# A change to a kernel

A Trainium2 kernel in Tile. Each change is traced through the code before it is run; then its result is given, and at the end why.

## The inputs

From the reference program:

~~~python
kernel_name = 'mk_adaln_ffn_d2_seqx_r4_dd6d52'
~~~

The reference program's inputs, by name, type and shape:

~~~text
x: float32 [128, 64, 1024]
cond_128: float32 [128, 128]
fside_S_0: float32 [64]
L0_cond_W0: float32 [128, 128]
L0_cond_b0: float32 [128]
L0_cond_W1: float32 [128, 128]
L0_cond_b1: float32 [128]
L0_cond_W2: float32 [128, 8]
L0_cond_b2: float32 [8]
L0_cond_weight: float32 [8, 64, 64, 1]
L0_cond_bias_k: float32 [8, 64]
L0_ffn_A: float32 [1024, 128]
L0_ffn_B: float32 [1024, 128]
L0_ffn_bias: float32 [1024]
L1_cond_weight: float32 [64, 16, 9]
L1_cond_c_weight: float32 [64, 128]
L1_ffn_W_up: float32 [1024, 1024]
L1_ffn_gate_w: float32 [4, 1024]
L1_ffn_expert_bias: float32 [4]
L1_ffn_lora_A: float32 [4, 8, 1024]
L1_ffn_lora_B: float32 [4, 1024, 8]
~~~

## The kernel

This version passes the check below.

~~~python
from contextlib import ExitStack
import numpy as np
import concourse.bass as bass
import concourse.tile as tile
from concourse import mybir
from concourse.masks import make_identity
from concourse._compat import with_exitstack
F32 = mybir.dt.float32
AF = mybir.ActivationFunctionType
ALU = mybir.AluOpType
AX = mybir.AxisListType
PSUM = bass.MemoryType.PSUM
P = 128
NB, CH, L = 128, 64, 1024
NPAIR = NB // 2
GP = 2
NG = NPAIR // GP
NC = L // P
Q = 8
GC = 16
NGC = CH // GC
BG = 2 * NGC
PAD = 4
E, R = 4, 8
ER = E * R
GL = E + ER
HC = NC // 2
H = P // 2
N = 512
GT = 64
NX = 3
NBD = 3
FIRST = 4
PLAIN = 2
PK = tuple(np.cumsum([0, P, P, 1, 1, P, 8, 8, CH, CH, E]).tolist())
@with_exitstack
def block(ctx: ExitStack, tc: tile.TileContext, a: dict, out: bass.AP):
    nc = tc.nc
    const = ctx.enter_context(tc.tile_pool(name="const", bufs=1))
    xpool = ctx.enter_context(tc.tile_pool(name="xpool", bufs=8))
    xtp = ctx.enter_context(tc.tile_pool(name="xtp", bufs=3))
    ps = ctx.enter_context(tc.tile_pool(name="ps", bufs=4, space=PSUM))
    psb = ctx.enter_context(tc.tile_pool(name="psb", bufs=1, space=PSUM))
    xbp = ctx.enter_context(tc.tile_pool(name="xbp", bufs=2))
    x1d = ctx.enter_context(tc.tile_pool(name="x1d", bufs=NX, space=bass.MemoryType.DRAM))
    bcp = ctx.enter_context(tc.tile_pool(name="bcp", bufs=3))
    z0p = ctx.enter_context(tc.tile_pool(name="z0p", bufs=2))
    cvp = ctx.enter_context(tc.tile_pool(name="cvp", bufs=1))
    ytp = ctx.enter_context(tc.tile_pool(name="ytp", bufs=2))
    sp = ctx.enter_context(tc.tile_pool(name="sp", bufs=2))
    sums = ctx.enter_context(tc.tile_pool(name="sums", bufs=1))
    tmp = ctx.enter_context(tc.tile_pool(name="tmp", bufs=1))
    dram = ctx.enter_context(tc.tile_pool(name="dram", bufs=1, space=bass.MemoryType.DRAM))
    ET = mybir.EngineType
    ctx.enter_context(tc.manual_schedule(engines={ET.PE, ET.Pool, ET.SP, ET.Activation, ET.DVE}))
    def bank(name):
        return ps.tile([P, 512], F32, tag="bank", name=name)
    def loaded(name, shape, src=None, tag=None, eng=nc.sync):
        t = const.tile(shape, F32, tag=tag or name, name=name)
        eng.dma_start(t, a[name] if src is None else src)
        return t
    ident = const.tile([P, P], F32, name="ident")
    make_identity(nc, ident)
    xs, xts, bds, aggbs, ctxs = {}, {}, {}, {}, {}
    def load_x(pr, eng=nc.gpsimd):
        xts[pr] = xtp.tile([P, NC, P], F32, tag="xt", name=f"xt{pr}")
        xs[pr] = xpool.tile([P, L], F32, tag="x", name=f"x{pr}")
        eng.dma_start(xts[pr], a["xt"][pr])
        eng.dma_start(xs[pr], a["x"][pr])
    BD = []
    for i in range(NBD):
        t = const.tile([P, GP, 2, CH], F32, name=f"bd{i}")
        nc.vector.memset(t, 0.0)
        BD.append(t)
    pk = const.tile([P, PK[-1]], F32, name="pk")
    nc.sync.dma_start(pk[:, : PK[4]], a["pk"][:, : PK[4]])
    nc.sync.dma_start(pk[:, PK[4] :], a["pk"][:, PK[4] :])
    condT, w0, b0, b1, w1, w2, b2, cwT, fs, ebias = (pk[:, f:t] for f, t in zip(PK, PK[1:]))
    warm = const.tile([P, 1], F32, name="warm")
    nc.vector.memset(warm, 0.0)
    nc.scalar.activation(warm, warm, AF.Gelu)
    bk = loaded("bias_k", [8, CH])
    bt = loaded("B", [P, NC, P])
    load_x(0, nc.sync)
    at = loaded("AT", [P, L])
    wk = loaded("wk", [P, 8, 2, CH], eng=nc.scalar)
    W, W12 = {}, []
    def load_w(name, eng):
        W[name] = const.tile([P, HC, N], F32, name=f"w{name}")
        eng.dma_start(W[name], a[f"w{name}"])
    def load_w12(eng):
        for h in range(2):
            W12.append(tmp.tile([P, HC // 2, N], F32, tag=f"tmp{h}", name=f"w12_{h}"))
            eng.dma_start(W12[h], a["w12"][:, h * HC // 2 : (h + 1) * HC // 2])
    def w_sum(name, x, y):
        W[name] = const.tile([P, HC, N], F32, name=f"w{name}")
        if "12" not in (x, y):
            nc.vector.tensor_tensor(W[name], W[x], W[y], ALU.subtract)
            return
        for h in range(2):
            part = slice(h * HC // 2, (h + 1) * HC // 2)
            u, w = (W12[h] if n == "12" else W[n][:, part] for n in (x, y))
            nc.vector.tensor_tensor(W[name][:, part], u, w, ALU.subtract)
    X = []
    for i in range(NX):
        t = cvp.tile([P, BG, P + 1], F32, tag=f"X{i}", name=f"X{i}")
        nc.gpsimd.memset(t[0 : P // 2, :, 0:1], 0.0)
        nc.gpsimd.memset(t[P // 2 : P, :, P : P + 1], 0.0)
        X.append(t)
    att = const.tile([P, 4, 32], F32, name="att")
    nc.gpsimd.memset(att, 0.0)
    ones = const.tile([P, P], F32, name="ones")
    nc.gpsimd.memset(ones, 1.0)
    rank = const.tile([P, E], F32, name="rank")
    for e in range(E):
        nc.gpsimd.memset(rank[:, e : e + 1], float(E - e))
    sel = const.tile([P, FIRST, CH, 2], F32, name="sel")
    nc.vector.tensor_copy(
        sel,
        ident[:, : 2 * FIRST].rearrange("p (t b) -> p t b", b=2).unsqueeze(2).to_broadcast([P, FIRST, CH, 2]),
    )
    fold = const.tile([P, GL], F32, name="fold")
    nc.vector.tensor_tensor(fold, ident[:, :GL], ident[:, GT : GT + GL], ALU.add)
    aggd = dram.tile([NB, CH, CH], F32, name="aggd")
    ctxd = dram.tile([NB, CH], F32, name="ctxd")
    aggbd = dram.tile([NB, CH], F32, name="aggbd")
    def load_cond(g):
        if g * GP >= FIRST:
            bds[g] = BD[g % NBD]
            for b in range(2):
                nc.sync.dma_start(
                    bds[g].rearrange("(r two) t b o -> two r t b o", two=2)[b, :, :, b, :],
                    aggd.rearrange("(t two) r o -> two r t o", two=2)[b, :, g * GP : (g + 1) * GP],
                )
            load_rows(g, aggbs, aggbd, "ab")
        load_rows(g, ctxs, ctxd, "cx")
    def load_rows(g, tiles, src, tag):
        tiles[g] = bcp.tile([P, GP, 2, CH], F32, tag=tag, name=f"{tag}{g}")
        nc.sync.dma_start(
            tiles[g].rearrange("p t b o -> p (t b o)"),
            src[2 * g * GP : 2 * (g + 1) * GP].rearrange("b o -> (b o)").unsqueeze(0).partition_broadcast(P),
        )
    def mlp(w, h, b, name):
        p = bank(f"p{name}")
        nc.tensor.matmul(p[:, :NB], w, h, start=True, stop=True)
        o = const.tile([P, NB], F32, tag=name, name=name)
        nc.scalar.activation(o, p[:, :NB], AF.Gelu, bias=b)
        return o
    def spare(j, name):
        return psb.tile([P, N], F32, tag=f"pb{j}", name=name)
    def busy(p, n):
        for _ in range(n):
            nc.tensor.matmul(p[:, :P], ident, ident, start=True, stop=True)
    def condition():
        idle = spare(0, "idle")
        busy(idle, 3)
        h = mlp(w0, condT, b0, "h0")
        busy(idle, 1)
        h = mlp(w1, h, b1, "h1")
        busy(idle, 1)
        p = bank("plogit")
        nc.tensor.matmul(p[:, :8], h, w2, start=True, stop=True)
        lg = const.tile([P, 8], F32, name="lg0")
        nc.vector.tensor_tensor(lg, p[:, :8], b2, ALU.add)
        nmx = const.tile([P, 1], F32, name="nmx")
        nc.vector.tensor_reduce(nmx, lg, AX.X, ALU.max, negate=True)
        ex = const.tile([P, 8], F32, name="ex")
        nc.scalar.activation(ex, lg, AF.Exp, bias=nmx)
        context_all()
        b_row(range(3))
        sm = const.tile([P, 1], F32, name="sm")
        nc.vector.tensor_reduce(sm, ex, AX.X, ALU.add)
        rs = const.tile([P, 1], F32, name="rs")
        nc.vector.reciprocal(rs, sm)
        nc.vector.tensor_scalar(att[:, :, :8], ex.unsqueeze(1).to_broadcast([P, 4, 8]), rs, None, ALU.mult)
    def turn_att():
        p = bank("pattT")
        nc.tensor.transpose(p[:, :P], att.rearrange("p j k -> p (j k)"), ident)
        nc.scalar.copy(attT, p[:, :P])
    def b_row(chunks):
        if 0 in chunks:
            sums_of_b.append(spare(2, "pbs8"))
        for c in chunks:
            nc.tensor.matmul(sums_of_b[0][:8, :P], ones[:, :8], bt[:, c], start=c == 0, stop=c == NC - 1)
        if NC - 1 in chunks:
            nc.scalar.copy(bs8, sums_of_b[0][:8, :P])
    def b_column():
        p = spare(3, "pbsum")
        nc.tensor.matmul(p[:, :1], bs8[:1, :], ones[:1, :1], start=True, stop=True)
        nc.scalar.copy(bsum, p[:, :1])
    attx, bdx, mv = {}, {}, {}
    def own_att(pr):
        p = bank(f"pattx{pr}")
        nc.tensor.matmul(p[:, :8], sel[:, pr].rearrange("p o b -> p (o b)"), att[:, 0, :8], start=True, stop=True)
        attx[pr] = const.tile([P, 8], F32, name=f"attx{pr}")
        nc.vector.tensor_copy(attx[pr], p[:, :8])
    def own_bias(pr):
        mv[pr] = const.tile([8, 2, CH], F32, name=f"mv{pr}")
        for b in range(2):
            nc.scalar.activation(mv[pr][:, b], bk, AF.Copy, scale=attT[:8, 2 * pr + b : 2 * pr + b + 1])
    def own_bd(pr):
        bdx[pr] = const.tile([P, 2, CH], F32, name=f"bdx{pr}")
        for k in range(8):
            w = attx[pr][:, k : k + 1]
            if k == 0:
                nc.vector.tensor_scalar(bdx[pr], wk[:, k], w, None, ALU.mult)
            else:
                nc.vector.scalar_tensor_tensor(bdx[pr], wk[:, k], w, bdx[pr], ALU.mult, ALU.add)
    bs8 = const.tile([8, P], F32, name="bs8")
    attT = const.tile([P, NB], F32, name="attT")
    bsum = const.tile([P, 1], F32, name="bsum")
    def context_all():
        p = spare(1, "pctx")
        nc.tensor.matmul(p[:, :CH], condT, cwT, start=True, stop=True)
        o = const.tile([NB, CH], F32, name="ctx")
        nc.vector.tensor_tensor(o, p[:, :CH], fs, ALU.add)
        nc.sync.dma_start(ctxd, o)
    def agg_b_all():
        p = bank("paggb")
        nc.tensor.matmul(p[:, :CH], attT[:8, :], bk, start=True, stop=True)
        o = const.tile([NB, CH], F32, name="aggb")
        nc.scalar.copy(o, p[:, :CH])
        aggs.append((aggbd, o))
    aggs = []
    def agg_all():
        first = ytp.tile([NB, 4, 512], F32, tag="yt", name="agg0")
        second = [xpool.tile([NB, 2, 512], F32, tag="x", name=f"agg1{j}") for j in range(2)]
        to = aggd.rearrange("b i o -> b (i o)").rearrange("b (j h n) -> h b j n", j=4, h=2)
        aggs.extend([(to[0], first), (to[1][:, :2], second[0]), (to[1][:, 2:], second[1])])
        for h in range(2):
            ps4 = [spare(j, f"pagg{h}_{j}") for j in range(4)]
            for j in range(4):
                rows = slice(32 * j, 32 * (j + 1))
                nc.tensor.matmul(ps4[j], attT[rows, :], wa[rows, h], start=True, stop=True)
            for j in range(4):
                to = second[j // 2][:, j % 2] if h else first[:, j]
                if j % 2:
                    nc.scalar.copy(to, ps4[j])
                else:
                    nc.vector.tensor_copy(to, ps4[j])
            yield
    def agg_out():
        for to, agg in aggs:
            nc.sync.dma_start(to, agg)
    xbs, z0s, yts, opened, sums_of_b = {}, {}, {}, {}, []
    diffs, pms, m2s, pcs = {}, {}, {}, {}
    def layer0_in(pr):
        xt = xts.pop(pr)
        pxb = bank(f"pxb{pr}")
        for c in range(NC):
            nc.tensor.matmul(pxb[:, :P], xt[:, c, :], bt[:, c, :], start=(c == 0), stop=(c == NC - 1))
        xb = xbp.tile([P, P], F32, tag="xb", name=f"xb{pr}")
        nc.scalar.copy(xb, pxb[:, :P])
        xbs[pr] = xb
    def layer0_mix(pr):
        g, t = pr // GP, pr % GP
        own = pr < FIRST
        pz = bank(f"pz{pr}")
        bd = bdx[pr] if own else bds[g][:, t]
        nc.tensor.matmul(pz[:, :P], xbs.pop(pr), bd.rearrange("p b o -> p (b o)"), start=True, stop=not own)
        z0 = z0p.tile([P, P], F32, tag="z0", name=f"z0_{pr}")
        to = z0.rearrange("k (o b) -> k b o", b=2)
        pzv = pz[:, :P].rearrange("k (b o) -> k b o", b=2)
        if own:
            nc.tensor.matmul(pz[:, :P], bs8, mv[pr].rearrange("k b o -> k (b o)"), start=False, stop=True)
            nc.scalar.copy(to, pzv)
        else:
            nc.vector.scalar_tensor_tensor(to, aggbs[g][:, t], bsum, pzv, ALU.mult, ALU.add)
        z0s[pr] = z0
    def layer0_out(pr, then=None):
        x, z0 = xs[pr], z0s.pop(pr)
        xt = X[pr % NX]
        d = x1d.tile([Q, P, P], F32, tag="x1d", name=f"x1d{pr}")
        dv = d.rearrange("q (c g) m -> (q c) g m", g=BG)
        h = P // 2
        for hf in range(2):
            cols = slice(hf * 512, (hf + 1) * 512)
            qs = slice(hf * Q // 2, (hf + 1) * Q // 2)
            pd = bank(f"pd{pr}_{hf}")
            nc.tensor.matmul(pd, z0, at[:, cols], start=True, stop=True)
            nc.vector.tensor_tensor(x[:, cols], pd, x[:, cols], ALU.add)
            nc.sync.dma_start(
                d[qs].rearrange("q r m -> r q m"), x[:, cols].rearrange("r (q m) -> r q m", m=P)
            )
        if then:
            then()
        nc.sync.dma_start(xt[h:, :, :P], dv[:h])
        nc.sync.dma_start(xt[:h, :, 1 : P + 1], dv[h:])
    def blocks(pr, b, g, first):
        skip = first // 2
        run = X[pr % NX][:, 2 * g + b, skip : skip + P]
        return run.rearrange("p (m two) -> p two m", two=2)[:, first - skip]
    def by_group(v):
        return v.rearrange("m (g q o) -> m g q o", g=NGC, q=Q)
    def context(pr, b, rows=slice(0, P)):
        v = ctxs[pr // GP][rows, pr % GP, b].rearrange("m (g o) -> m g o", g=NGC)
        return v.unsqueeze(2).to_broadcast([v.shape[0], NGC, Q, GC])
    def differences(pr):
        xt = X[pr % NX]
        diffs[pr] = tmp.tile([P, BG, 2, H], F32, tag=f"tmp{pr % 2}", name=f"df{pr}")
        at_even, at_odd, after = (
            xt[:, :, s : s + P].rearrange("p g (m two) -> p g m two", two=2)[:, :, :, i]
            for s, i in ((0, 0), (0, 1), (1, 1))
        )
        nc.gpsimd.tensor_tensor(diffs[pr][:, :, 0], at_even, at_odd, ALU.subtract)
        nc.gpsimd.tensor_tensor(diffs[pr][:, :, 1], after, at_odd, ALU.subtract)
    def shared_in(pr):
        pm = bank(f"pm{pr}")
        for g in range(NGC):
            for b in range(2):
                nc.tensor.matmul(
                    pm[b * H : (b + 1) * H, g * P : (g + 1) * P],
                    blocks(pr, b, g, 1),
                    wsum[:, g],
                    start=True,
                    stop=True,
                )
        pms[pr] = pm
    def shared_out(pr):
        pm = pms.pop(pr)
        m2 = const.tile([P, 2, 512], F32, tag=("wk", "wa")[pr % 2], name=f"m2_{pr}")
        for b in range(2):
            half = slice(b * H, (b + 1) * H)
            nc.vector.tensor_tensor(by_group(m2[half, b]), by_group(pm[half]), context(pr, b, half), ALU.add)
        for b in range(2):
            half, other = slice(b * H, (b + 1) * H), slice((1 - b) * H, (2 - b) * H)
            nc.scalar.copy(m2[other, b], m2[half, b])
        m2s[pr] = m2
    def conv_in(pr, b):
        pc = pcs[pr, b] = bank(f"pc{pr}_{b}")
        for g in range(NGC):
            cols = slice(g * P, (g + 1) * P)
            if pr < PLAIN:
                for s in range(2):
                    for o in range(2):
                        nc.tensor.matmul(
                            pc[o * H : (o + 1) * H, cols],
                            blocks(pr, b, g, o + s),
                            ws[:, g, s],
                            start=(s == 0),
                            stop=(s == 1),
                        )
            else:
                for o in range(2):
                    nc.tensor.matmul(
                        pc[o * H : (o + 1) * H, cols],
                        diffs[pr][:, 2 * g + b, o],
                        ws[:, g, o],
                        start=True,
                        stop=True,
                    )
    def conv_out(pr, b):
        if pr % 2 == 0 and b == 0:
            yts[pr // 2] = ytp.tile([P, 2, Q, P], F32, tag="yt", name=f"yt{pr // 2}")
        yt = yts[pr // 2][:, pr % 2]
        nc.vector.tensor_tensor(
            yt.rearrange("m q (o g two) -> m two g q o", two=2, g=NGC)[:, b],
            by_group(pcs.pop((pr, b))),
            context(pr, b) if pr < PLAIN else by_group(m2s[pr][:, b]),
            ALU.add,
        )
    def conv(pr):
        for b in range(2):
            conv_in(pr, b)
            conv_out(pr, b)
    def product(to, yt, w, first=True):
        for c in range(HC):
            nc.tensor.matmul(
                to, yt[:, c], w[:, c], start=first and c == 0, stop=c == HC - 1, skip_group_check=not first
            )
    def halves(d):
        yt = yts[d]
        return [[yt[:, t, h * HC : (h + 1) * HC] for h in range(2)] for t in range(2)]
    def ffn_a(d):
        opened[d] = [psb.tile([P, N], F32, tag=f"pb{i}", name=f"pb{i}_{d}") for i in range(4)]
        product(opened[d][0], halves(d)[0][0], W["11"])
        v = sums.tile([P, N], F32, tag="v", name=f"v{d}")
        nc.scalar.copy(v, opened[d][0])
        return v
    def ffn_sums(d):
        (a0, a1), (b0, b1) = halves(d)
        s = [sums.tile([P, HC, P], F32, tag=f"s{i}", name=f"s{i}_{d}") for i in range(4)]
        nc.gpsimd.tensor_tensor(s[0], b0, b1, ALU.add)
        nc.gpsimd.tensor_tensor(s[1], s[0], a0, ALU.subtract)
        nc.gpsimd.tensor_tensor(s[2], a0, b0, ALU.subtract)
        nc.gpsimd.tensor_tensor(s[3], a1, s[1], ALU.subtract)
        return s
    def gate_in(d):
        yt = yts[d]
        pg = bank(f"pg{d}")
        for c in range(NC):
            rows = slice(c % 2 * GT, (c % 2 + 1) * GT)
            nc.tensor.matmul(
                pg[rows, : 2 * P].rearrange("m (t r) -> m t r", t=2),
                gl[:, c, :],
                yt[:, :, c],
                start=c < 2,
                stop=c >= NC - 2,
            )
        zg = sp.tile([P, 2, P], F32, tag="zg", name=f"zg{d}")
        nc.scalar.copy(zg.rearrange("p t r -> p (t r)"), pg[:, : 2 * P])
        return zg
    def gate(d, zg):
        pt = bank(f"pgt{d}")
        for t in range(2):
            nc.tensor.matmul(pt[:, t * GL : (t + 1) * GL], zg[:, t], fold, start=True, stop=True)
        pv = pt[:, : 2 * GL].rearrange("p (t c) -> p t c", t=2)
        lg = sp.tile([P, 2, E], F32, tag="lg", name=f"lg{d}")
        nc.vector.tensor_tensor(lg, pv[:, :, :E], ebias.unsqueeze(1).to_broadcast([P, 2, E]), ALU.add)
        mx = sp.tile([P, 2], F32, tag="mx", name=f"mx{d}")
        nc.vector.tensor_reduce(mx, lg, AX.X, ALU.max)
        sc = sp.tile([P, 2, E], F32, tag="sc", name=f"sc{d}")
        nc.vector.tensor_tensor(sc, lg, mx.unsqueeze(2).to_broadcast([P, 2, E]), ALU.is_equal)
        nc.vector.tensor_tensor(sc, sc, rank.unsqueeze(1).to_broadcast([P, 2, E]), ALU.mult)
        ms = sp.tile([P, 2], F32, tag="ms", name=f"ms{d}")
        nc.vector.tensor_reduce(ms, sc, AX.X, ALU.max)
        oh = sp.tile([P, 2, E], F32, tag="oh", name=f"oh{d}")
        nc.vector.tensor_tensor(oh, sc, ms.unsqueeze(2).to_broadcast([P, 2, E]), ALU.is_equal)
        zm = sp.tile([P, 2, 2, E, R], F32, tag="zm", name=f"zm{d}")
        for h in range(2):
            nc.vector.tensor_tensor(
                zm[:, :, h],
                pv[:, :, E:].rearrange("p t (e r) -> p t e r", e=E),
                oh.unsqueeze(3).to_broadcast([P, 2, E, R]),
                ALU.mult,
            )
        return zm
    def turn(d, zm):
        p = bank(f"pzt{d}")
        nc.tensor.transpose(p[:, :P], zm.rearrange("p t h e r -> p (t h e r)"), ident)
        zt = sp.tile([P, P], F32, tag="zt", name=f"zt{d}")
        nc.scalar.copy(zt, p[:, :P])
        return zt
    def ffn(d, v, s):
        (a0, a1), (b0, b1) = halves(d)
        p = opened.pop(d)
        xa, xb = xs.pop(2 * d), xs.pop(2 * d + 1)
        lo, hi = slice(0, N), slice(N, L)
        if d:
            product(p[0], a1, W["21"], False)
        zg = gate_in(d)
        if 2 * d + 2 < NPAIR:
            shared_in(2 * d + 2)
            shared_out(2 * d + 2)
        product(p[1], s[1], W["T2"])
        u2 = sums.tile([P, N], F32, tag="u2", name=f"u2_{d}")
        nc.vector.tensor_tensor(u2, p[1], v, ALU.add)
        zm = gate(d, zg)
        product(p[2], s[2], W["T3"])
        u3 = sums.tile([P, N], F32, tag="u3", name=f"u3_{d}")
        nc.vector.tensor_tensor(u3, p[2], u2, ALU.add)
        nc.gpsimd.tensor_tensor(xa[:, hi], xa[:, hi], u2, ALU.add)
        nc.gpsimd.tensor_tensor(xb[:, lo], xb[:, lo], u2, ALU.add)
        nc.gpsimd.tensor_tensor(xb[:, hi], xb[:, hi], u3, ALU.add)
        product(p[3], s[0], W["T1"])
        zt = turn(d, zm)
        nc.vector.tensor_tensor(xb[:, hi], p[3], xb[:, hi], ALU.add)
        product(p[2], b1, W["-T4"], False)
        product(p[3], s[3], W["22"], False)
        del yts[d]
        last = bank(f"pl{d}")
        for j, to in enumerate((p[0], p[3], p[2], last)):
            rows = slice(j * ER, (j + 1) * ER)
            nc.tensor.matmul(to, zt[rows, :], lb[rows, :], start=j == 3, stop=True, skip_group_check=j < 3)
        for x, cols, part in ((xa, lo, p[0]), (xa, hi, p[3]), (xb, lo, p[2]), (xb, hi, last)):
            nc.vector.tensor_tensor(x[:, cols], part, x[:, cols], ALU.add)
            if part is p[3]:
                nc.sync.dma_start(out[2 * d], xa)
        nc.sync.dma_start(out[2 * d + 1], xb)
    def add_fbias(pr, eng):
        eng.tensor_tensor(xs[pr], xs[pr], fbias, ALU.add)
    def layer0(pr):
        layer0_in(pr)
        layer0_mix(pr)
        layer0_out(pr)
    def between(d, A, B, a, b):
        ahead = A < NPAIR
        conv_in(a, 0)
        conv_in(a, 1)
        shared_in(b)
        conv_out(a, 0)
        conv_out(a, 1)
        if ahead:
            layer0_in(A)
        shared_out(b)
        if ahead:
            layer0_in(B)
            layer0_mix(A)
        conv_in(b, 0)
        conv_in(b, 1)
        conv_out(b, 0)
        conv_out(b, 1)
        if ahead:
            layer0_out(A)
            layer0_mix(B)
        v = ffn_a(d)
        if ahead:
            layer0_out(B)
        return v
    condition()
    fbias = loaded("ffn_bias", [P, L], a["ffn_bias"].unsqueeze(0).partition_broadcast(P), eng=nc.scalar)
    xts[1] = xtp.tile([P, NC, P], F32, tag="xt", name="xt1")
    nc.scalar.dma_start(xts[1], a["xt"][1])
    wa = loaded("wa", [P, 2, 512], eng=nc.scalar)
    xs[1] = xpool.tile([P, L], F32, tag="x", name="x1")
    nc.scalar.dma_start(xs[1], a["x"][1])
    ws = loaded("ws", [P, NGC, 2, P], eng=nc.scalar)
    own_att(0)
    own_att(1)
    turn_att()
    b_row(range(3, NC))
    own_bias(0)
    layer0_in(0)
    own_bd(0)
    add_fbias(0, nc.vector)
    layer0_mix(0)
    b_column()
    agg_b_all()
    layer0_out(0, lambda: load_x(2, nc.sync))
    own_bd(1)
    add_fbias(1, nc.vector)
    own_bias(1)
    load_cond(0)
    load_w("11", nc.sync)
    add_fbias(2, nc.gpsimd)
    layer0_in(1)
    agg = agg_all()
    next(agg)
    layer0_mix(1)
    own_att(2)
    def rest():
        load_w("21", nc.sync)
        load_cond(1)
    layer0_out(1, rest)
    load_w12(nc.sync)
    load_w("22", nc.sync)
    load_x(3, nc.sync)
    gl = loaded("gl", [P, NC, GT])
    lb = loaded("lb", [P, N])
    add_fbias(3, nc.gpsimd)
    next(agg)
    own_bd(2)
    own_bias(2)
    conv(0)
    own_att(3)
    own_bd(3)
    own_bias(3)
    layer0(2)
    v = ffn_a(0)
    w_sum("T1", "12", "11")
    conv(1)
    w_sum("T2", "22", "T1")
    load_x(4)
    load_x(5)
    product(opened[0][0], halves(0)[0][1], W["21"], False)
    layer0(3)
    w_sum("T3", "22", "12")
    w_sum("-T4", "21", "T2")
    agg_out()
    wsum = const.tile([P, NGC, P], F32, tag="sel", name="wsum")
    nc.gpsimd.tensor_tensor(wsum, ws[:, :, 0], ws[:, :, 1], ALU.add)
    for d in range(NPAIR // 2):
        pairs = [pr for pr in (2 * d + 4, 2 * d + 5) if pr < NPAIR]
        more = 2 * d + 2 < NPAIR
        s = ffn_sums(d)
        if more:
            differences(2 * d + 2)
        if pairs:
            load_cond(d + 2)
        for pr in pairs:
            add_fbias(pr, nc.gpsimd)
        if more:
            differences(2 * d + 3)
        ffn(d, v, s)
        for pr in (2 * d + 6, 2 * d + 7):
            if pr < NPAIR:
                load_x(pr)
        if more:
            v = between(d + 1, 2 * d + 4, 2 * d + 5, 2 * d + 2, 2 * d + 3)
def _by_rows(v):
    v = v.reshape(2, NGC, GC, *v.shape[2:])
    return np.moveaxis(v, (2, 1, 0), (0, 1, 2)).reshape(P, *v.shape[3:])
def _by_channel(w, axis):
    return np.take(w, np.arange(CH).reshape(NGC, GC).T.ravel(), axis)
def _phased(w):
    return w.reshape(*w.shape[:-1], P, Q).swapaxes(-1, -2).reshape(w.shape)
def _rows(w):
    n = w.shape[0]
    return _phased(w).T.reshape(Q, P, n).transpose(1, 0, 2)
def _even_first(w):
    return np.concatenate([w[0::2], w[1::2]])
def _taps(w):
    ws = np.zeros((Q, GC, NGC, 2, Q, GC), w.dtype)
    for g in range(NGC):
        own = w[g * GC : (g + 1) * GC]
        for s in range(2):
            for p in range(Q):
                for q in range(Q):
                    k = Q * s + p - q
                    if 0 <= k < w.shape[2]:
                        ws[p, :, g, s, q, :] = own[:, :, k].T
    return ws.reshape(P, NGC, 2, P)
def kernel(**inputs):
    import concourse.bacc as bacc
    from concourse.bass_utils import run_bass_kernel_spmd
    i = {k: np.asarray(v) for k, v in inputs.items()}
    x = _phased(np.stack([_by_rows(i["x"][2 * t : 2 * t + 2]) for t in range(NPAIR)]))
    w = _by_channel(_by_channel(i["L0_cond_weight"][..., 0], 1), 2).transpose(2, 0, 1)[..., None]
    wup = _even_first(_phased(_rows(i["L1_ffn_W_up"])))
    lora_b = _phased(i["L1_ffn_lora_B"].transpose(0, 2, 1).reshape(ER, L))
    lora_a = i["L1_ffn_lora_A"].reshape(ER, L)
    arrays = {
        "x": x,
        "xt": x.reshape(NPAIR, P, NC, P).transpose(0, 3, 2, 1),
        "pk": np.concatenate(
            [
                i["cond_128"].T,
                i["L0_cond_W0"],
                i["L0_cond_b0"][:, None],
                i["L0_cond_b1"][:, None],
                i["L0_cond_W1"],
                i["L0_cond_W2"],
                np.tile(i["L0_cond_b2"], (P, 1)),
                i["L1_cond_c_weight"].T,
                np.tile(i["fside_S_0"], (P, 1)),
                np.tile(i["L1_ffn_expert_bias"], (P, 1)),
            ],
            1,
        ),
        "wk": np.stack(
            [np.pad(w, ((0, 0),) * 3 + ((b, 1 - b),)) for b in range(2)], 1
        ).reshape(P, 8, CH, 2).swapaxes(2, 3),
        "wa": np.pad(
            w[..., 0].swapaxes(0, 1).reshape(8, 4, 1024).swapaxes(0, 1), ((0, 0), (0, 24), (0, 0))
        ).reshape(P, 2, 512),
        "bias_k": _by_channel(i["L0_cond_bias_k"], 1),
        "AT": _phased(i["L0_ffn_A"].T),
        "B": _rows(i["L0_ffn_B"].T),
        "ffn_bias": _phased(i["L0_ffn_bias"]),
        "ws": _taps(i["L1_cond_weight"]),
        "gl": np.pad(
            _even_first(_rows(np.concatenate([i["L1_ffn_gate_w"], lora_a]))), ((0, 0), (0, 0), (0, GT - GL))
        ),
        **{
            f"w{h + 1}{k + 1}": wup[:, h * HC : (h + 1) * HC, k * N : (k + 1) * N]
            for h in range(2)
            for k in range(2)
        },
        "lb": np.concatenate([lora_b[:, :N], lora_b[:, N:]] * 2),
    }
    arrays = {k: np.ascontiguousarray(v) for k, v in arrays.items()}
    nc = bacc.Bacc("TRN2", target_bir_lowering=False, num_devices=1)
    aps = {
        k: nc.dram_tensor(f"in_{k}", v.shape, mybir.dt.from_np(v.dtype), kind="ExternalInput").ap()
        for k, v in arrays.items()
    }
    out = nc.dram_tensor("out", (NPAIR, P, L), F32, kind="ExternalOutput").ap()
    with tile.TileContext(nc) as tc:
        block(tc, aps, out)
    r = run_bass_kernel_spmd(nc, [{f"in_{k}": v for k, v in arrays.items()}], core_ids=[0])
    got = r.results[0]["out"].reshape(NPAIR, GC, NGC, 2, Q, P)
    return np.ascontiguousarray(got.transpose(0, 3, 2, 1, 5, 4)).reshape(NB, CH, L)
~~~

## The check

Each version is built for the chip and then run in the instruction-level simulator with its race detector on. The run must end, and the outputs must be finite and agree with the reference within bounds. A version can fail by a data race, a semaphore race, a deadlock, NaN or inf, wrong values, a read of memory that it has not written, or a refusal by the build. The simulator fills memory that was never written with NaN and refuses most reads of bytes that still belong to an earlier tile. Tile gives a tile its slot at its first write; tiles of one tag take their slots in the order in which the code first writes them, while other ready work may be reordered; a deadlock over slots is found when the kernel is built.

## Change 1, to the kernel above

~~~diff
--- before.py
+++ after.py
@@ -167,7 +167,6 @@
         ex = const.tile([P, 8], F32, name="ex")
         nc.scalar.activation(ex, lg, AF.Exp, bias=nmx)
         context_all()
-        b_row(range(3))
         sm = const.tile([P, 1], F32, name="sm")
         nc.vector.tensor_reduce(sm, ex, AX.X, ALU.add)
         rs = const.tile([P, 1], F32, name="rs")
@@ -177,13 +176,11 @@
         p = bank("pattT")
         nc.tensor.transpose(p[:, :P], att.rearrange("p j k -> p (j k)"), ident)
         nc.scalar.copy(attT, p[:, :P])
-    def b_row(chunks):
-        if 0 in chunks:
-            sums_of_b.append(spare(2, "pbs8"))
-        for c in chunks:
-            nc.tensor.matmul(sums_of_b[0][:8, :P], ones[:, :8], bt[:, c], start=c == 0, stop=c == NC - 1)
-        if NC - 1 in chunks:
-            nc.scalar.copy(bs8, sums_of_b[0][:8, :P])
+    def b_row():
+        p = spare(2, "pbs8")
+        for c in range(NC):
+            nc.tensor.matmul(p[:8, :P], ones[:, :8], bt[:, c], start=c == 0, stop=c == NC - 1)
+        nc.scalar.copy(bs8, p[:8, :P])
     def b_column():
         p = spare(3, "pbsum")
         nc.tensor.matmul(p[:, :1], bs8[:1, :], ones[:1, :1], start=True, stop=True)
@@ -242,7 +239,7 @@
     def agg_out():
         for to, agg in aggs:
             nc.sync.dma_start(to, agg)
-    xbs, z0s, yts, opened, sums_of_b = {}, {}, {}, {}, []
+    xbs, z0s, yts, opened = {}, {}, {}, {}
     diffs, pms, m2s, pcs = {}, {}, {}, {}
     def layer0_in(pr):
         xt = xts.pop(pr)
@@ -431,7 +428,7 @@
         zt = sp.tile([P, P], F32, tag="zt", name=f"zt{d}")
         nc.scalar.copy(zt, p[:, :P])
         return zt
-    def ffn(d, v, s):
+    def ffn(d, v, s, then=None):
         (a0, a1), (b0, b1) = halves(d)
         p = opened.pop(d)
         xa, xb = xs.pop(2 * d), xs.pop(2 * d + 1)
@@ -442,6 +439,8 @@
         if 2 * d + 2 < NPAIR:
             shared_in(2 * d + 2)
             shared_out(2 * d + 2)
+        if then:
+            then()
         product(p[1], s[1], W["T2"])
         u2 = sums.tile([P, N], F32, tag="u2", name=f"u2_{d}")
         nc.vector.tensor_tensor(u2, p[1], v, ALU.add)
@@ -505,60 +504,64 @@
     xs[1] = xpool.tile([P, L], F32, tag="x", name="x1")
     nc.scalar.dma_start(xs[1], a["x"][1])
     ws = loaded("ws", [P, NGC, 2, P], eng=nc.scalar)
+    load_x(2, nc.sync)
     own_att(0)
     own_att(1)
     turn_att()
-    b_row(range(3, NC))
     own_bias(0)
     layer0_in(0)
+    b_row()
     own_bd(0)
     add_fbias(0, nc.vector)
+    own_bd(1)
     layer0_mix(0)
+    load_w("11", nc.scalar)
     b_column()
     agg_b_all()
-    layer0_out(0, lambda: load_x(2, nc.sync))
-    own_bd(1)
-    add_fbias(1, nc.vector)
     own_bias(1)
     load_cond(0)
-    load_w("11", nc.sync)
+    layer0_out(0)
+    load_w12(nc.sync)
+    add_fbias(1, nc.vector)
     add_fbias(2, nc.gpsimd)
     layer0_in(1)
     agg = agg_all()
     next(agg)
     layer0_mix(1)
     own_att(2)
-    def rest():
-        load_w("21", nc.sync)
-        load_cond(1)
-    layer0_out(1, rest)
-    load_w12(nc.sync)
-    load_w("22", nc.sync)
+    own_att(3)
+    load_cond(1)
+    layer0_out(1, lambda: load_w("22", nc.sync))
+    load_w("21", nc.sync)
     load_x(3, nc.sync)
     gl = loaded("gl", [P, NC, GT])
     lb = loaded("lb", [P, N])
     add_fbias(3, nc.gpsimd)
+    wsum = const.tile([P, NGC, P], F32, tag="sel", name="wsum")
+    nc.gpsimd.tensor_tensor(wsum, ws[:, :, 0], ws[:, :, 1], ALU.add)
     next(agg)
     own_bd(2)
     own_bias(2)
+    layer0_in(2)
     conv(0)
-    own_att(3)
+    layer0_mix(2)
+    layer0_out(2)
+    w_sum("T1", "12", "11")
     own_bd(3)
     own_bias(3)
-    layer0(2)
     v = ffn_a(0)
-    w_sum("T1", "12", "11")
     conv(1)
-    w_sum("T2", "22", "T1")
     load_x(4)
     load_x(5)
+    layer0_in(3)
+    w_sum("T2", "22", "T1")
+    w_sum("T3", "22", "12")
     product(opened[0][0], halves(0)[0][1], W["21"], False)
-    layer0(3)
-    w_sum("T3", "22", "12")
+    layer0_mix(3)
     w_sum("-T4", "21", "T2")
-    agg_out()
-    wsum = const.tile([P, NGC, P], F32, tag="sel", name="wsum")
-    nc.gpsimd.tensor_tensor(wsum, ws[:, :, 0], ws[:, :, 1], ALU.add)
+    def fourth():
+        layer0_out(3)
+        agg_out()
     for d in range(NPAIR // 2):
         pairs = [pr for pr in (2 * d + 4, 2 * d + 5) if pr < NPAIR]
         more = 2 * d + 2 < NPAIR
@@ -569,9 +572,9 @@
             load_cond(d + 2)
         for pr in pairs:
             add_fbias(pr, nc.gpsimd)
+        ffn(d, v, s, None if d else fourth)
         if more:
             differences(2 * d + 3)
-        ffn(d, v, s)
         for pr in (2 * d + 6, 2 * d + 7):
             if pr < NPAIR:
                 load_x(pr)
~~~

### Trace

1. The hunks in the diff's order.
 - `condition()`: the call `b_row(range(3))` goes.
 - `b_row` becomes one accumulation of all eight chunks in `spare(2)` (tag `pb2`), copied to `bs8`; the list `sums_of_b` goes.
 - `ffn` gains `then`, called after `shared_out(2 * d + 2)` and before the `T2` product.
 - Start-up: `load_x(2, nc.sync)` moves up (tags `xt`, `x`). `b_row()` sits after `layer0_in(0)`, `own_bd(1)` comes before `layer0_mix(0)`, and `load_w("11")` goes onto the scalar queue. `load_cond(0)` and `load_cond(1)` come before their `layer0_out`; `load_w12`, `own_att(3)` and `wsum` (tag `sel`) come earlier. Layers 2 and 3 are split into in, mix and out.
 - `layer0_out(3)` and `agg_out()` are wrapped in `fourth()`, which writes `X[0]`, `aggd` and `aggbd`.
 - Loop: `ffn(d, v, s, None if d else fourth)` now precedes `differences(2 * d + 3)` (tag `tmp1`).

2. `b_row`. Is `bs8` written before its readers? The new body runs c = 0 with `start`, c = 1..6 with neither flag, and c = 7 with `stop`, all into partitions 0-7, columns 0-127 of `pb2`. Then `nc.scalar.copy(bs8, p[:8, :P])`. The readers are `layer0_mix(0)`, whose second matmul takes `bs8`, and `b_column`, which takes `bs8[:1, :]`. Both come after `b_row()` in the code. The operands `ones` and `bt` are filled in the setup. No other group is open in `pb2`, so no other group's start flag can clear its bits, and the split version's interleaving is simply gone. No use of `sums_of_b` remains. Closed by the position of `b_row()`.

3. The xt and x slots. `xt` has 3 buffers, first written xt0, xt1, xt2, xt3. The early `load_x(2)` takes the third slot without waiting. xt3 waits for `layer0_in(0)`, which is earlier on PE. xt4 waits for `layer0_in(1)`, and xt5 for `layer0_in(2)`, now before `conv(0)`. Tag `x` has 8 buffers: x0, x1, x2, x3, agg10, agg11, x4, x5 in order of first write, because the second `next(agg)` makes the first writes of agg10 and agg11 after `load_x(3)`. x6 needs one release among these, and x0's output DMA is inside `ffn(0)`, ahead of `load_x(6)`. No cycle appears here.

4. Does the early `wsum` take the `sel` slot too soon? The readers of `sel` are `own_att(0..3)`. In the new order `own_att(2)` and `own_att(3)` both precede `wsum = const.tile(... tag="sel" ...)`. Its inputs, the two halves of `ws`, come from the scalar-queue load. It is a GpSimd add with SBUF operands, which is legal. Closed by `own_att(3)` standing before `load_cond(1)`.

5. `own_bd(1)` needs `attx[1]` from `own_att(1)` and `wk`; both are there. `own_bias(1)` needs `attT` from `turn_att()`, which is earlier, and `layer0_mix(1)` reads `mv[1]` later. `own_bias(0)` still follows `turn_att()`. The tag `wk` is next taken by `m2_2` in `ffn(0)`, after `own_bd(3)`.

6. Weights. `w_sum("T1")` needs W12 and `W["11"]`; both are loaded earlier. `T2` needs `W["22"]`, issued in `layer0_out(1)`'s `then`, and T1. `T3` needs 22 and 12; `-T4` needs 21 and T2. All are defined in dictionary order. `tmp0` and `tmp1` pass from W12 to df2 and df3 after T3, which is before the loop. The scalar queue may issue a plain DMA. Closed.

7. `differences(2 * d + 3)`. On d = 0 it reads `X[3 % 3] = X[0]`, filled by `layer0_out(3)`, which is now inside `ffn(0)`. The difference was moved after `ffn`, so it still follows that write. `conv_in(3)` in `between` reads df3 afterwards. `shared_in(2)` reads `X[2]`, filled by `layer0_out(2)`. In a middle trip, d = 5, `differences(13)` follows `ffn(5)` and reads `X[1]`, filled in the previous `between`. On the last trip `more` is false. Closed.

8. `fourth()` also contains `agg_out()`. Who reads `aggd` and `aggbd`, and when? The only DMAs into them come from `for to, agg in aggs: nc.sync.dma_start(to, agg)`. `agg_b_all` and `agg_all` merely append to `aggs`. The readers are in `load_cond(g)` under `if g * GP >= FIRST`. With GP = 2 and FIRST = 4, g = 0 and g = 1 skip that branch, so the start-up calls touch only `ctxd`, which `context_all` has written. g = 2 gives 4 >= 4 and enters it.

9. Where is `load_cond(2)` called? Trip d = 0 has `pairs = [4, 5]`, so the body runs `ffn_sums(0)`, `differences(2)`, then `if pairs: load_cond(d + 2)`, which is `load_cond(2)`. Only afterwards comes `ffn(0, v, s, fourth)`, and inside it `fourth()` runs `agg_out()`. Before the change `agg_out()` stood ahead of the loop. Now `load_cond(2)` issues two DMAs from `aggd` into `BD[2]`, and one from `aggbd` through `load_rows(2, aggbs, aggbd, "ab")`, before any instruction has written either DRAM tile.

10. Could dependency tracking put the write first? Tile derives dependencies from the order in which accesses are written in the code. The earlier access is the read, so the later `agg_out()` writes become write-after-read and wait for it. The engines are also listed in `manual_schedule`, and reads and writes share the sync queue, read first. Nothing places the aggregate there earlier: `aggd = dram.tile(...)` only names the tile, and there is no initial fill. The pool is `bufs=1`, with no earlier tile of that tag holding valid data.

11. What follows from the read? The source bytes are NaN fill. `BD[2]` and `aggbs[2]` would then feed `layer0_mix(4)` and `layer0_mix(5)`, so pairs 4 and 5 would carry NaN if the read were let through. Trips d >= 1 read after `agg_out()` and are sound. Whether the read is refused as such or surfaces later as NaN depends on the checker; the unwritten read comes first in either case.

12. Remaining place: `layer0_out(3)` inside `ffn(0)`. It takes two banks after `pg0` and `pm2` have been drained by the scalar copy into zg and by `shared_out(2)`. z0 for pair 3 is already made by `layer0_mix(3)`. Writing `X[0]` follows `conv(0)`'s reads in order. No fault here.

13. Weighing: slots, weights, `bs8`, `wsum` and `differences` all hold. The one fault is certain on every schedule: `load_cond(2)` reads `aggd` and `aggbd` on trip 0 ahead of their only writer. The forecast is a read of memory never written. NaN in the output is the next possibility, and a build-time cycle, from a read of a tile whose first write comes later on the same queue, is a lesser one.

Verdict before the run: it reads memory that it has not written, or goes out of bounds (chance of passing: 3 in 100).

### Result

The version produced NaN or inf.

~~~text
NonfiniteError: aggd_151 has 8192 nan elements, 100%
~~~

## Trying a fix

Steps 8 and 9 found it. The 8192 elements of `aggd_151`, all NaN, are 64 × 2 × 64, one of the two `BD[2]` loads in `load_cond(2)`. `agg_out()` must precede the loop; that also cures the `aggbd` read, and `layer0_out(3)` stays in `fourth`.

~~~diff
--- before.py
+++ after.py
@@ -560,7 +560,7 @@
     layer0_mix(3)
     w_sum("-T4", "21", "T2")
+    agg_out()
     def fourth():
         layer0_out(3)
-        agg_out()
     for d in range(NPAIR // 2):
         pairs = [pr for pr in (2 * d + 4, 2 * d + 5) if pr < NPAIR]
~~~

All DMAs into `aggd` and `aggbd` now stand before `load_cond(2)` in the code, so its reads wait for written data. Their sources are complete after the second `next(agg)`, so the sync queue waits for nothing later. The slots of agg0, agg10 and agg11 are released no later than before. The remaining risk is a second fault in the moved `layer0_out(3)` or `differences(2 * d + 3)`; program order and slot order show none. Chance of passing: 90 in 100.

The patched version passed the check.

The run confirms that `aggd` and `aggbd` are now written before `load_cond(2)` reads them; the patched version was not run on a chip. The patch cures the fault and keeps `layer0_out(3)` inside `ffn(0)`. It gives up only the late place of `agg_out()`. The code shows another place to mend, which no run tested: move `load_cond(d + 2)` behind `ffn`, ahead of `between`.

## Why change 1 failed

The rule comes from the code, with the fill from the check: neither `aggd` nor `aggbd` has an initial write, so the first read of each must follow `agg_out()`, the only writer. Before the change, `agg_out()` stood ahead of the loop, and so ahead of the first `load_cond` that passes `g * GP >= FIRST`.

A chip would be harmed, though this is not run: `layer0_mix(4)` and `layer0_mix(5)` would take whatever bytes DRAM held, wrong though perhaps finite.

The trace in hindsight. Steps 8 and 9 decided the case and hold. Step 13 ranked NaN second, after a refused read of unwritten memory; the run reports NaN, found in `aggd` itself, which also settles what step 11 left open.

Step 12 is false in "takes two banks after `pg0` and `pm2` have been drained". Tag `bank` has 4 buffers and the four tiles before `pd3_0` are pxb3, pz3, pg0 and pm2, so once pxb3 and pz3 are released the two new tiles need not wait for `pg0` or `pm2`. The patched version keeps `layer0_out(3)` in that place and passes, so step 12's conclusion of no fault stands.

Step 2 names too few readers of `bs8`: `layer0_mix(1)`, `layer0_mix(2)` and `layer0_mix(3)` read it too, since `own` is true for them. They all come after `b_row()` in the code, so its conclusion stands.

To carry over. When a write is moved into a callback that runs inside a loop trip, list every read of that DRAM tile between the write's old place and its new one, and check that the bytes each takes are still written before it. Tile orders accesses to the same bytes as the code writes them, so a read placed first is simply ordered first.
